# A change to a kernel

A Trainium2 kernel in Tile. Each change is traced through the code before it is run; then its result is given, and at the end why.

## The inputs

From the reference program:

~~~python
kernel_name = 'mk_gps_d4_gnn_r32_3acf6d'
~~~

The reference program's inputs, by name, type and shape:

~~~text
x: float32 [3125, 256]
src: int32 [50000]
dst: int32 [50000]
edge_weight: float32 [50000]
node_vec: float32 [3125]
L0_gnn_weight: float32 [256, 256]
L0_gnn_bias: float32 [256]
L0_mix_Wq: float32 [256, 256]
L0_mix_bq: float32 [256]
L0_mix_Wk: float32 [256, 256]
L0_mix_bk: float32 [256]
L0_mix_Wv: float32 [256, 256]
L0_mix_bv: float32 [256]
L0_mix_Wo: float32 [256, 256]
L0_mix_bo: float32 [256]
L0_mix_W1: float32 [256, 1024]
L0_mix_b1: float32 [1024]
L0_mix_W2: float32 [1024, 256]
L0_mix_b2: float32 [256]
L0_mix_ln1_g: float32 [256]
L0_mix_ln1_b: float32 [256]
L0_mix_ln2_g: float32 [256]
L0_mix_ln2_b: float32 [256]
L0_ffn_Wr: float32 [256, 8]
L0_ffn_br: float32 [8]
L0_ffn_W1: float32 [8, 256, 256]
L0_ffn_b1: float32 [8, 256]
L0_ffn_g1: float32 [8, 256]
L0_ffn_be1: float32 [8, 256]
L0_ffn_m1: float32 [8, 256]
L0_ffn_v1: float32 [8, 256]
L0_ffn_W2: float32 [8, 256, 256]
L0_ffn_b2: float32 [8, 256]
L0_ffn_g2: float32 [8, 256]
L0_ffn_be2: float32 [8, 256]
L0_ffn_m2: float32 [8, 256]
L0_ffn_v2: float32 [8, 256]
L0_ffn_Wo: float32 [8, 256, 256]
L0_ffn_bo: float32 [8, 256]
L1_gnn_W1: float32 [512, 256]
L1_gnn_a_src1: float32 [1, 4, 128]
L1_gnn_a_dst1: float32 [1, 4, 128]
L1_gnn_b1: float32 [512]
L1_gnn_W2: float32 [256, 512]
L1_gnn_a_src2: float32 [1, 1, 256]
L1_gnn_a_dst2: float32 [1, 1, 256]
L1_gnn_b2: float32 [256]
L1_mix_kln_weight: float32 [8, 1, 32]
L1_mix_kln_bias: float32 [8, 1, 32]
L1_mix_vln_weight: float32 [8, 1, 32]
L1_mix_vln_bias: float32 [8, 1, 32]
L1_ffn_Wr: float32 [256, 8]
L1_ffn_W1s: float32 [256, 1024]
L1_ffn_b1s: float32 [1024]
L1_ffn_W2s: float32 [1024, 256]
L1_ffn_b2s: float32 [256]
L1_ffn_W1p: float32 [8, 256, 1024]
L1_ffn_b1p: float32 [8, 1024]
L1_ffn_W2p: float32 [8, 1024, 256]
L1_ffn_b2p: float32 [8, 256]
L2_gnn_W1: float32 [256, 256]
L2_gnn_a_src1: float32 [4, 64]
L2_gnn_a_dst1: float32 [4, 64]
L2_gnn_b1: float32 [256]
L2_gnn_W2: float32 [256, 256]
L2_gnn_a_src2: float32 [1, 256]
L2_gnn_a_dst2: float32 [1, 256]
L2_gnn_b2: float32 [256]
L2_mix_t: float32 [4]
L2_mix_w_qkv: float32 [256, 384]
L2_mix_mem_kv: float32 [2, 4, 32, 4]
L2_mix_w_out: float32 [128, 256]
L2_mix_b_out: float32 [256]
L2_mix_g_out: float32 [256]
L2_mix_g_pre: float32 [256]
L2_ffn_attention_mask: float32 [8, 1, 1, 128]
L2_ffn_wr: float32 [256, 1]
L2_ffn_br: float32 [1]
L2_ffn_w1: float32 [256, 1024]
L2_ffn_b1: float32 [1024]
L2_ffn_w2: float32 [1024, 256]
L2_ffn_b2: float32 [256]
L3_gnn_gat_w: float32 [256, 256]
L3_gnn_gat_a_src: float32 [4, 64]
L3_gnn_gat_a_tgt: float32 [4, 64]
L3_gnn_gat_b: float32 [256]
L3_gnn_ln_local_g: float32 [256]
L3_gnn_ln_local_b: float32 [256]
L3_gnn_ln_global_g: float32 [256]
L3_gnn_ln_global_b: float32 [256]
L3_gnn_ln2_g: float32 [256]
L3_gnn_ln2_b: float32 [256]
L3_gnn_in_proj_w: float32 [512, 256]
L3_gnn_conv_w: float32 [256, 4]
L3_gnn_conv_b: float32 [256]
L3_gnn_x_proj_w: float32 [48, 256]
L3_gnn_dt_proj_w: float32 [256, 16]
L3_gnn_dt_proj_b: float32 [256]
L3_gnn_A_log: float32 [256, 16]
L3_gnn_D_param: float32 [256]
L3_gnn_out_proj_w: float32 [256, 256]
L3_gnn_wl: float32 [256, 256]
L3_gnn_wg: float32 [256, 256]
L3_gnn_ff1_w: float32 [512, 256]
L3_gnn_ff1_b: float32 [512]
L3_gnn_ff2_w: float32 [256, 512]
L3_gnn_ff2_b: float32 [256]
L3_mix_Wq: float32 [256, 256]
L3_mix_Wk: float32 [256, 256]
L3_mix_Wv: float32 [256, 256]
L3_mix_Wm: float32 [256, 256]
L3_mix_W1: float32 [512, 512]
L3_mix_W2: float32 [512, 256]
L3_mix_g1: float32 [256]
L3_mix_b1: float32 [256]
L3_mix_g2: float32 [256]
L3_mix_b2: float32 [256]
L3_ffn_gate_w: float32 [256, 8]
L3_ffn_gate_b: float32 [8]
L3_ffn_w1: float32 [8, 256, 1024]
L3_ffn_b1: float32 [8, 1024]
L3_ffn_w2: float32 [8, 1024, 256]
L3_ffn_b2: float32 [8, 256]
~~~

## The kernel

This version passes the check below. Parts that the changes do not touch are left out, as marked.

~~~python
from contextlib import ExitStack
from itertools import chain
import numpy as np
import concourse.bacc as bacc
import concourse.bass as bass
import concourse.tile as tile
from concourse import mybir
from concourse.bass_utils import run_bass_kernel_spmd
from concourse.masks import make_identity
F32 = mybir.dt.float32
BF16 = mybir.dt.bfloat16
I32 = mybir.dt.int32
# ... lines 13 to 15 left out
PSUM = bass.MemoryType.PSUM
DRAM = bass.MemoryType.DRAM
N = 3125
D = 256
E = 50000
P = 125
NT = N // P
# ... lines 23 to 25 left out
GW = GB * P
# ... lines 27 to 29 left out
WIN = 8
# ... lines 31 to 36 left out
SC = NB // P + 2
# ... lines 38 to 48 left out
MAXB = (2 * N + 8 * (BLK - 1)) // BLK
OFTEN = 29
CAP = 489
GROUPS = [(g, min(4, NT - g)) for g in range(0, NT, 4)]
# ... lines 53 to 65 left out
LISTS, LISTED = list_sizes()
LB = -(-LISTED // 128)
class Net:
    def __init__(self, tc, ins):
        self.tc, self.nc, self.ins = tc, tc.nc, ins
        self.flip = 0
    def pool(self, name, bufs=1, space=None, side=None):
# ... lines 73 to 78 left out
    def evac(self, out, in_):
        self.flip ^= 1
        if self.flip:
            self.nc.vector.tensor_copy(out, in_)
        else:
            self.nc.scalar.copy(out, in_)
# ... lines 85 to 147 left out
    def turn(self, psum, out, x, nt, chunks=KC, evac=None):
# ... lines 149 to 173 left out
    def begin(self, es):
# ... lines 175 to 178 left out
        self.ident = c.tile([128, 128], F32, name="ident")
        make_identity(nc, self.ident)
        self.X = c.tile([P, NT, D], F32, name="X")
# ... lines 182 to 187 left out
        self.earlier = c.tile([P, P], F32, name="earlier")
        nc.vector.tensor_scalar(self.earlier, self.diff, 0.0, None, op0=ALU.is_lt)
# ... lines 190 to 219 left out
    def marks(self, out, values, first, op=ALU.is_equal):
        p, k, w, _ = out.shape
# ... lines 222 to 233 left out
        self.sums = ExitStack()
# ... lines 235 to 254 left out
        self.tiles, self.places_in = q, r
# ... lines 256 to 261 left out
        ps = self.few.tile([128, 512], F32, name="few")
# ... lines 263 to 265 left out
            before = self.found2.tile([P, step // 2, TURNS + 1, 2], BF16, name="before")
# ... lines 267 to 275 left out
    def prepare_adjacency(self):
# ... lines 277 to 280 left out
        ps = self.few.tile([128, 512], F32, name="few")
# ... lines 282 to 298 left out
        more = self.dram.tile([2 * P, 2], F32, name="more")
        for k, (j0, j1, n, c, p) in enumerate(MORE):
# ... lines 301 to 309 left out
        at = tp.tile([P, SC], I32, name="at")
# ... lines 311 to 332 left out
                bank = self.banks.tile([128, 4, 128], F32, name="bank")
# ... lines 334 to 337 left out
        one = tp.tile([P, 1], F32, name="one")
        nc.vector.memset(one, 1.0)
        ps = self.few.tile([128, 512], F32, name="few")
# ... lines 341 to 361 left out
        ps = self.few.tile([128, 512], F32, name="few")
# ... lines 363 to 373 left out
    def prepare_lists(self):
# ... lines 375 to 387 left out
        at = tp.tile([128, LB], I32, name="l_at")
        nc.vector.tensor_copy(at, start)
# ... lines 390 to 392 left out
        for b in range(LB):
            self.gather(got[:, b].rearrange("p e k -> p (e k)"), self.records, at[:, b:b + 1])
# ... lines 395 to 412 left out
        bank = self.banks.tile([128, 4, 128], F32, name="bank")
        for k, what in enumerate((dest, held)):
            for b in range(LB):
                nc.tensor.transpose(bank[:, k * LB + b, :], what[:, b, :], self.ident)
# ... lines 417 to 424 left out
        one = tp.tile([128, 1], F32, name="l_one")
        nc.vector.memset(one, 1.0)
        ps = self.few.tile([128, 512], F32, name="few")
# ... lines 428 to 441 left out
    def edge_marks(self, pool, d, code, steps, place):
        nc = self.nc
        q0, n = LISTS[d]
        most = max(n for _, n in LISTS.values())
# ... lines 446 to 449 left out
        row = pool.tile([128, most * SLOT], BF16, name="l_row", bufs=2)
# ... lines 451 to 455 left out
    def fill_adjacency(self):
        nc = self.nc
        stretches = [(0, NB, 0)] + [(c * P + p, (j1 - j0) * n, k + 1)
                                    for k, (j0, j1, n, c, p) in enumerate(MORE)]
        marked = {}
        def marks_of(index):
            f, n, k = next(t for t in stretches if t[0] <= index < t[0] + t[1])
# ... lines 463 to 475 left out
        thick = max(j1 for _, j1, n, _, _ in MORE if n > 1)
        most = []
        for b0 in range(0, NB, CHUNK * BANK):
            n = min(CHUNK * BANK, NB - b0)
            block = self.blocks.tile([P, NT, CHUNK * BANK * FEW], F32, name="block")
            for j0 in range(b0, b0 + n, BANK):
                m = min(BANK, b0 + n - j0)
                bank = self.banks.tile([128, 4, 128], F32, name="bank")
                todo = [(j, j) for j in range(j0, j0 + m)]
                for f, t, k, c, p in MORE:
                    todo += [(j, c * P + p + (j - f) * k + i) for j in range(max(j0, f), min(j0 + m, t))
                             for i in range(k)]
                for i, (j, index) in enumerate(todo):
                    place, code = marks_of(index)
                    nc.tensor.matmul(bank[:P, j - j0, :P], place, code, start=(i == 0),
                                     stop=(i == len(todo) - 1), skip_group_check=True)
                o = (j0 - b0) * FEW
# ... lines 493 to 495 left out
            for part in (slice(0, EVEN), slice(EVEN, P)):
                stores.append(nc.sync.dma_start(rows[part, :, b0 * FEW:(b0 + n) * FEW],
                                                block[part, :, :n * FEW]))
            if b0 < thick:
                most.append(self.kept.tile([P, 1], F32, name=f"most{len(most)}"))
                nc.vector.tensor_reduce(most[-1], block[:, :, :min(n, thick - b0) * FEW], axis=AX.XY, op=ALU.max)
                if b0 + n >= thick:
# ... lines 503 to 505 left out
                    nc.tensor.transpose(ps[:1, :P], most[-1], self.ident[:P, :P])
# ... lines 507 to 511 left out
        self.apart(stores, "other destinations, or other sources")
    def any_adjacency(self):
        nc, tc = self.nc, self.tc
        with ExitStack() as es:
# ... lines 516 to 521 left out
            nc.sync.dma_start(si, self.ins["src"].rearrange("(p c) -> p c", p=P))
            nc.sync.dma_start(di, self.ins["dst"].rearrange("(p c) -> p c", p=P))
# ... lines 524 to 540 left out
            wt = ap.tile([P, (2 * WIN - 1) * P], F32, name="wt")
            nc.vector.memset(wt[:, :(WIN - 1) * P], 1.0)
            nc.vector.memset(wt[:, WIN * P:], 1024.0)
            mid = wt[:, (WIN - 1) * P:WIN * P]
            nc.vector.tensor_scalar(mid, self.diff, 0.0, 1024.0, op0=ALU.is_gt, op1=ALU.mult)
            nc.vector.tensor_add(mid, mid, self.earlier)
            sums = ap.tile([P, EC], F32, name="sums")
# ... lines 548 to 551 left out
            windows = [[] for _ in range(EC // WIN)]
            for c0 in range(0, EC, step):
                for w0 in range(c0, c0 + step, WIN):
                    ps = pp.tile([128, WIN // 4, 512], F32, name="ps_key")
                    for j in range(WIN):
                        nc.tensor.transpose(ps[:P, j // 4, j % 4 * P:(j % 4 + 1) * P],
                                            key[:, w0 + j:w0 + j + 1].to_broadcast([P, P]),
                                            self.ident[:P, :P])
                    for j in range(WIN):
                        scr = wp.tile([P, WIN // 4, 4 * P], F32, name="scr")
                        nc.vector.scalar_tensor_tensor(
                            scr, ps[:P, :, :4 * P], key[:, w0 + j:w0 + j + 1],
                            wt[:, (WIN - 1 - j) * P:(2 * WIN - 1 - j) * P].rearrange("p (b f) -> p b f", f=4 * P),
                            op0=ALU.is_equal, op1=ALU.mult, accum_out=sums[:, w0 + j:w0 + j + 1])
                cs = slice(c0, c0 + step)
# ... lines 567 to 570 left out
                for c in range(c0, c0 + step):
# ... lines 572 to 576 left out
                    if w < EC // WIN - 1:
                        for other in windows[w]:
                            tc.declare_no_dep(st.ins, other.ins, reason="cells of one window differ")
                    for other in windows[w - 1] if w else ():
                        tc.add_manual_dep(st.ins, other.ins.name, mybir.DependencyInfo(
# ... lines 582 to 584 left out
    def layer_input(self, pool=None, xn=None, xnt=None, pp=None):
# ... lines 586 to 588 left out
        with self.pool("li", 2) as wp, ExitStack() as es:
            pp = pp or es.enter_context(self.pool("li_ps", 4, PSUM))
            for g, n in GROUPS:
                self.normed(wp, xn[:, g:g + n, :], self.X[:, g:g + n, :], n, 1e-5, "li")
                self.turn(pp, xnt[:, :, g * P:(g + n) * P], xn[:, g:g + n, :], n)
# ... lines 594 to 604 left out
    def hidden_steps(self, psum, out, w1, xt, chunks, func, bias=None, scale=None):
        nt = xt[0].shape[-1]
        for f in range(chunks):
            ps = psum.tile([128, 512], F32, name="ps_hidden", tag="mm")
# ... lines 609 to 616 left out
    def outward_steps(self, psum, ht, w2, chunks, n, use, bias=None):
        for j0 in range(0, n, 2):
            ps = psum.tile([128, 512], F32, name="ps_out", tag="mm")
            for j in range(j0, min(j0 + 2, n)):
                y = ps[:P, (j - j0) * D:(j - j0 + 1) * D]
# ... lines 622 to 624 left out
            for j in range(j0, min(j0 + 2, n)):
                use(j, ps[:P, (j - j0) * D:(j - j0 + 1) * D])
            yield
    def attention_keys(self, wp, prefix, xnt, biased, banks):
        nc = self.nc
        kvs = wp.tile([128, KC, 132], F32, name="kvs")
        with ExitStack() as es:
# ... lines 632 to 636 left out
            for k, name in enumerate(("Wk", "Wv")):
                nc.sync.dma_start(wkv[:, :, k * D:(k + 1) * D],
                                  self.ins[prefix + name].rearrange("(c p) m -> p c m", p=128))
            more = []
            if biased:
# ... lines 642 to 646 left out
                more = [(ones, bkv)]
            acc = ap.tile([128, KC, 256], F32, name="kv")
            for i in range(NT):
                ps = pp.tile([128, 512], F32, name="ps_kv", tag="mm")
                self.product(ps[:P, :], [xnt[:, c, i * P:(i + 1) * P] for c in range(KC)] + [a for a, _ in more],
                             [wkv[:, c, :] for c in range(KC)] + [b for _, b in more])
# ... lines 653 to 668 left out
    def attention_queries(self, qp, pp, xs, wq, kvs, n):
# ... lines 670 to 682 left out
        self.turn(pp, att[:, :, :w], o[:, :n, :], n, evac=nc.scalar.copy)
# ... lines 684 to 700 left out
    def probabilities(self, pool, psum, xnt, wr, br=None, p=None, g=0, n=NT):
        nc = self.nc
        if p is None:
            p = pool.tile([P, NT, 8], F32, name="prob")
        ps = psum.tile([128, 512], F32, name="ps_router", tag="mm")
# ... lines 706 to 712 left out
        else:
            nc.vector.tensor_add(part, logits, br[:, None, :].to_broadcast([P, n, 8]))
        m = pool.tile([P, n], F32, name="prob_m")
        nc.vector.tensor_reduce(m, part, axis=AX.X, op=ALU.max)
        nc.vector.tensor_sub(part, part, m[:, :, None].to_broadcast([P, n, 8]))
        nc.scalar.activation(part, part, AF.Exp)
        nc.vector.tensor_reduce(m, part, axis=AX.X, op=ALU.add)
# ... lines 720 to 737 stand in the diff
        with ExitStack() as es:
            wp = es.enter_context(self.pool("m0_w"))
            kp = es.enter_context(self.pool("m0", 2))
            wo = self.weight(wp, "L0_mix_Wo")
            w1 = self.weight(wp, "L0_mix_W1")
            w2 = self.weight(wp, "L0_mix_W2")
            b1 = self.cols(wp, "L0_mix_b1")
            g1, c1, g2, c2 = (self.rows(wp, "L0_mix_" + k) for k in ("ln1_g", "ln1_b", "ln2_g", "ln2_b"))
            g1t, c1t = (wp.tile([128, KC], F32, name=k) for k in ("ln1_gt", "ln1_bt"))
            for t, k in ((g1t, "ln1_g"), (c1t, "ln1_b")):
                nc.sync.dma_start(t, self.ins["L0_mix_" + k].rearrange("(c p) -> p c", p=128))
            bo, b2 = (self.parts(wp, "L0_mix_" + k) for k in ("bo", "b2"))
# ... lines 750 to 756 left out
            def front(g, n, into):
# ... lines 758 to 771 left out
                self.turn(pp, att[:, :, :w], o[:, :n, :], n, evac=nc.scalar.copy)
# ... lines 773 to 780 left out
                yield from self.outward_steps(pp, att, wo, KC, n, first, (ones, bo))
# ... lines 782 to 793 left out
            yield from front(*GROUPS[0], got)
            for k, (g, n) in enumerate(GROUPS):
                w = n * P
                y = got.pop()
                more = front(*GROUPS[k + 1], got) if k + 1 < len(GROUPS) else iter(())
# ... lines 799 to 803 left out
                for work in (tail, more, tail, more):
                    next(work, None)
# ... lines 806 to 811 left out
                for f, _ in enumerate(self.hidden_steps(pp, h[:, :, :w], w1, [x1t[:, c, :w] for c in range(KC)], 8,
                                                        AF.Relu, b1)):
                    if f in (2, 4, 6, 7):
                        next(more, None)
                    yield
                self.through(more)
# ... lines 818 to 821 left out
        pre = pool.tile([P, NT], F32, name="pre")
        self.nc.vector.tensor_scalar(pre, self.outdeg, 1.0, None, op0=ALU.max)
        self.rsqrt(pool, pre, pre, "pre")
        return w, pre
    def l0_gnn_project(self, pool, xnt, w, pre, pp):
        nc = self.nc
        h = [pool.tile([P, NT, D + 1], BF16, name=f"h0{k}") for k in range(3)]
        with self.pool("g0p_k", 3) as kp:
            for k in range(3):
                nc.gpsimd.memset(h[k][:, :, D:D + 1], float(k == 0))
            for g, n in GROUPS:
# ... lines 833 to 843 left out
    def l0_rest(self, h, rest):
        nc = self.nc
        with ExitStack() as es:
# ... lines 847 to 849 left out
            for g in range(NG):
                acc = [pp.tile([128, 512], F32, name=f"rest{b}") for b in range(GB)]
                for s in range(NT):
# ... lines 853 to 856 left out
                    more = ap.tile([P, GW], BF16, name="rmore")
                    nc.vector.tensor_sub(more, a, few)
                    for b in range(GB):
                        for k in range(3):
                            nc.tensor.matmul(acc[b][:P, :D + 1], more[:, b * P:(b + 1) * P], h[k][:, s, :],
# ... lines 862 to 867 left out
    def l0_gnn(self, project, rest, xnt, tp):
        nc = self.nc
        with ExitStack() as es:
# ... lines 871 to 876 left out
            for g in range(NG):
# ... lines 878 to 903 left out
                for b0, n in ((0, 3), (3, 2)):
# ... lines 905 to 907 left out
                    self.turn(tp, xnt[:, :, i * P:(i + n) * P], x[:, :n, :], n)
# ... lines 909 to 914 left out
    def l0_ffn(self, lp, xnt, arrive):
        nc = self.nc
        pre = "L0_ffn_"
        with ExitStack() as es:
            sp = es.enter_context(self.pool("f0"))
            wp = es.enter_context(self.pool("f0_w", 2))
            kp = es.enter_context(self.pool("f0_k", 2))
            pp = es.enter_context(self.pool("f0_ps", 4, PSUM))
            wr = self.weight(sp, pre + "Wr")
            br = self.rows(sp, pre + "br")
            prob = sp.tile([P, NT, 8], F32, name="prob")
            turns = [[GROUPS[0]], [GROUPS[-1], GROUPS[1]]] + [[group] for group in GROUPS[2:-1]]
            def route(turn):
# ... lines 928 to 934 stand in the diff
                s = sp.tile(list(v.shape), F32, name="bn_s" + k)
                nc.vector.tensor_scalar(v, v, 1e-3, None, op0=ALU.add)
                self.rsqrt(sp, s, v, "bn" + k)
                nc.vector.tensor_mul(s, s, g)
                nc.vector.tensor_sub(b, b, m)
                nc.vector.tensor_mul(b, b, s)
                nc.vector.tensor_add(b, b, be)
# ... lines 942 to 945 left out
            tiles = iter(LISTS)
            beside = iter(())
            for turn in turns:
                for e in range(8):
                    w1 = self.weight(wp, pre + "W1", view=self.ins[pre + "W1"][e])
                    w2 = self.weight(wp, pre + "W2", view=self.ins[pre + "W2"][e])
                    wo = self.weight(wp, pre + "Wo", view=self.ins[pre + "Wo"][e])
                    ce = slice(e * KC, (e + 1) * KC)
                    for g, n in turn:
# ... lines 955 to 957 left out
                        self.hidden(pp, h1[:, :, :w], w1, [xnt[:, c, g * P:g * P + w] for c in range(KC)],
                                    KC, AF.Relu, bias[0][:, ce], scale[0][:, ce])
                        self.hidden(pp, h2[:, :, :w], w2, [h1[:, c, :w] for c in range(KC)],
                                    KC, AF.Relu, bias[1][:, ce], scale[1][:, ce])
                        def use(j, ps):
                            x = self.X[:, g + j, :]
                            nc.vector.scalar_tensor_tensor(x, ps, prob[:, g + j, e:e + 1], x,
# ... lines 965 to 972 stand in the diff
                        if d is not None:
                            self.edge_marks(mk, d, *needs)
                    if e == 5 and turn is not turns[-1]:
                        route(turns[turns.index(turn) + 1])
                self.through(beside)
                beside = chain.from_iterable(arrive(pp, g, n) for g, n in turn)
            self.through(beside)
    def layer0(self):
        over = ExitStack()
        with self.under_way:
# ... lines 983 to 985 left out
            for k, _ in enumerate(self.l0_mix(self.xnt0)):
                if k in (6, 18):
                    next(lists, None)
                for _ in range(2 if k >= NT and k % 3 else 1):
                    next(fill, None)
# ... lines 991 to 1014 left out
        ends = GROUPS[0][0], GROUPS[-2][0] + GROUPS[-2][1] - 1
# ... lines 1016 to 1037 left out
    def project_steps(self, pool, xnt, prefix, wname, heads, names, tag, listed=False, weights=None):
        nc = self.nc
        m = self.ins[prefix + wname].shape[-1]
# ... lines 1041 to 1067 left out
    def edge_max(self, mp, rp, pp, top, al, heads, loops):
        nc = self.nc
        for g in range(NG):
# ... lines 1071 to 1085 left out
            for h in range(heads):
                for b0 in range(0, GB, 3):
                    n = min(3, GB - b0)
                    ps = pp.tile([128, 512], F32, name="ps_run")
                    for b in range(n):
                        nc.tensor.transpose(ps[:P, b * P:(b + 1) * P],
                                            run[:, h, (b0 + b) * P:(b0 + b + 1) * P],
                                            self.ident[:P, :P])
# ... lines 1094 to 1108 left out
    def gat_sum(self, h, al, c, heads, width, loops, use, spare=2):
        nc = self.nc
        per = min(512 // (width + 1), heads)
        banks = -(-GB * heads // per)
        with ExitStack() as es:
# ... lines 1114 to 1124 left out
            for g in range(NG):
# ... lines 1126 to 1138 left out
                def logits(s):
                    a = ap.tile([P, GW], F32, name="a")
                    self.load_edges(a, self.adj_rows(), s, g)
                    if loops and s // GB == g:
                        blk = a[:, (s % GB) * P:(s % GB + 1) * P]
                        nc.gpsimd.tensor_add(blk, blk, self.ident[:P, :P])
# ... lines 1145 to 1167 left out
    def gat_spans(self, pool, al, heads, listed=False):
# ... lines 1169 to 1176 left out
        with self.pool("sp_ps", 2, PSUM) as pp:
            for k0 in range(0, 2 * heads, 4):
                n = min(4, 2 * heads - k0)
                ps = pp.tile([128, 512], F32, name="ps_ext", tag="mm")
                for j in range(n):
                    nc.tensor.transpose(ps[:P, j * P:(j + 1) * P],
                                        ext[:, k0 + j:k0 + j + 1].to_broadcast([P, P]), self.ident[:P, :P])
# ... lines 1184 to 1194 left out
    def gat(self, h, al, heads, width, loops, use, eps=0.0):
# ... lines 1196 to 1212 left out
    def gat_factors(self, sp, far, al, heads, out=None):
# ... lines 1214 to 1216 left out
        pre = sp.tile([P, NT, heads], F32, name="gpre")
# ... lines 1218 to 1220 left out
        nc.scalar.activation(pre, over, AF.Exp, scale=0.2)
        nc.scalar.activation(over if out is None else out, over, AF.Exp, scale=0.8)
# ... lines 1223 to 1228 left out
    def gat_lists(self, far, full, h, al, heads, width, loops, use, plan):
        nc = self.nc
        groups, first, batch, flight, piece = plan
        one = width + 1
# ... lines 1233 to 1235 left out
        per = min(512 // one, heads)
        begin = sum(n for _, n in groups)
        lists = {d: LISTS[d] for d in range(begin, NT)}
        most = max(n for _, n in lists.values())
        with ExitStack() as es:
            sp = es.enter_context(self.pool("gl"))
            over = full[:, :, cells:]
            mine, _, pre = self.gat_factors(sp, far, al, heads, over)
# ... lines 1244 to 1253 left out
            banks = max(-(-n * heads // per) for _, n in groups)
            table = self.dram.tile([N, cells + heads], F32, name=f"list_rows{heads}_{width}_{loops}")
            waiting, active, jobs = [], [], []
            def advance():
                for job in active[::-1]:
                    if next(job, self) is self:
                        active.remove(job)
                if waiting:
                    job = waiting.pop(0)
                    if next(job, self) is not self:
                        active.append(job)
                if jobs:
                    job = jobs.pop(0)
                    if next(job, self) is not self:
                        jobs.insert(1, job)
            def given(more):
                for job in more:
                    next(job)
                jobs.extend(more)
            def edges(s, i0, n):
                a = ap.tile([P, n * P], F32, name="a")
                self.halves(nc.sync, a, self.adj_rows()[s * P:(s + 1) * P, i0 * P:(i0 + n) * P])
                if loops and i0 <= s < i0 + n:
                    blk = a[:, (s - i0) * P:(s - i0 + 1) * P]
                    nc.vector.tensor_add(blk, blk, self.ident[:P, :P])
# ... lines 1279 to 1311 left out
            def by_tile(sums, j, i, den=None):
                ps = pp.tile([128, 512], F32, name="ps_sum", tag="mm")
                for k in range(sums.shape[1]):
                    nc.tensor.transpose(ps[:P, k * 128:(k + 1) * 128], sums[:, k, j * P:(j + 1) * P], self.ident)
# ... lines 1316 to 1368 left out
                x = op.tile([P, heads, one], F32, name="sums")
# ... lines 1370 to 1444 left out
            for k, (d, j0) in enumerate(batches):
# ... lines 1446 to 1470 left out
                at = marks[:, j0 % piece:j0 % piece + m, :]
# ... lines 1472 to 1487 left out
                        x = op.tile([128, pairs, P], F32, name="sums", bufs=3)
# ... lines 1489 to 1504 left out
    def gat_products(self, far, h, al, heads, width, loops, use):
        nc = self.nc
        per = min(512 // (width + 1), heads)
        banks = -(-GB * heads // per)
        with ExitStack() as es:
# ... lines 1510 to 1534 left out
            for g in range(NG):
# ... lines 1536 to 1542 left out
                for s in range(NT):
                    a = ap.tile([P, GW], F32, name="a")
                    self.load_edges(a, self.adj_rows(), s, g)
                    if loops and s // GB == g:
                        blk = a[:, (s % GB) * P:(s % GB + 1) * P]
                        nc.vector.tensor_add(blk, blk, self.ident[:P, :P])
# ... lines 1549 to 1567 left out
                for job in jobs:
                    next(job)
            while jobs:
                advance()
    def sums_by_feature(self, es, mine, over, h, weigh, heads, width, loops, use):
        nc = self.nc
        pairs = heads // 2
        most = max(n for _, n in COLUMNS) * P
# ... lines 1576 to 1580 left out
        pp = es.enter_context(self.pool("gf_ps", 2, PSUM))
        def tile_work(sums, j, i):
            js = slice(j * P, (j + 1) * P)
            ps = pp.tile([128, 512], F32, name="ps_sum", tag="mm")
            for k in range(pairs + 1):
                nc.tensor.transpose(ps[:P, k * 128:(k + 1) * 128], sums[:, k, js], self.ident)
# ... lines 1587 to 1591 left out
        def advance():
            for job in active[::-1]:
                if next(job, self) is self:
                    active.remove(job)
            if waiting:
                job = waiting.pop(0)
                if next(job, self) is not self:
                    active.append(job)
        for i0, n in COLUMNS:
# ... lines 1601 to 1610 left out
            for s in range(NT):
                a = ap.tile([P, most], F32, name="a")
                self.halves(nc.sync, a[:, :w], self.adj_rows()[s * P:(s + 1) * P, i0 * P:i0 * P + w])
                if loops and i0 <= s < i0 + n:
                    blk = a[:, (s - i0) * P:(s - i0 + 1) * P]
                    nc.vector.tensor_add(blk, blk, self.ident[:P, :P])
# ... lines 1617 to 1640 left out
            sums = op.tile([128, pairs + 1, most], F32, name="sums")
# ... lines 1642 to 1683 left out
    def outcome(steps):
        while True:
            try:
                next(steps)
# ... lines 1688 to 1690 left out
    def through(steps):
        for _ in steps or ():
            pass
    def elu(self, pool, x, tag, bufs=None):
# ... lines 1695 to 1701 left out
    def last_weights(self, pool, prefix, wide):
        chunks = wide // 128
        w2 = pool.tile([128, chunks, D + 2], F32, name="w2a")
        self.nc.sync.dma_start(w2[:, :, :D], self.ins[prefix + "W2"].rearrange("(c p) m -> p c m", p=128))
# ... lines 1706 to 1709 left out
    def gat_heads(self, weights, h, al, h2, al2, heads, width, loops, eps):
# ... lines 1711 to 1717 left out
        with ExitStack() as es:
            kp = es.enter_context(self.pool("tg_k", 2))
            nc.gpsimd.memset(h2[:, :, :, D:D + 1], 1.0)
            def use1(pp, i, acc, eps):
# ... lines 1722 to 1727 left out
                for k in range(chunks):
                    nc.tensor.transpose(ps[:, k * P:(k + 1) * P], x[:, k * 128:(k + 1) * 128],
                                        self.ident[:P, :P])
# ... lines 1731 to 1738 left out
    def gat_last(self, prefix, h2, al2, loops, eps, xn, xnt):
        nc = self.nc
        with ExitStack() as es:
# ... lines 1742 to 1745 left out
            def use2(pp, i, acc, eps):
# ... lines 1747 to 1753 left out
                if whole:
                    g = i // GB * GB
                    self.centred(kp, xn[:, g:g + GB, :], self.X[:, g:g + GB, :], GB, "li")
                    for b0, n in ((0, 3), (3, 2)):
                        yield
                        self.turn(pp, xnt[:, :, (g + b0) * P:(g + b0 + n) * P], xn[:, g + b0:g + b0 + n, :], n,
                                  evac=nc.scalar.copy)
# ... lines 1761 to 1764 left out
        pre = "L1_mix_"
# ... lines 1766 to 1770 left out
    def l1_arrive(self, pp, g, n, first, last, xnt, kp, acc, gains):
        nc = self.nc
        kw, kb, vw, vb = gains
        X, out = self.X[:, g:g + n, :], kp.tile([P, 4, D], F32, name="xn")[:, :n, :]
# ... lines 1775 to 1777 left out
        self.turn(pp, xnt[:, :, g * P:(g + n) * P], out, n)
# ... lines 1779 to 1807 left out
        for j in range(n):
            for c in range(KC):
                cs = slice(c * 128, (c + 1) * 128)
# ... lines 1811 to 1844 left out
    def l1_ffn(self, given):
        nc = self.nc
        pre = "L1_ffn_"
        with ExitStack() as es:
# ... lines 1849 to 1857 left out
            with ExitStack() as es2:
                ip = es2.enter_context(self.pool("f1_i"))
                wide = ip.tile([P, NT, D + 4], F32, name="XN")
                xn = wide[:, :, :D]
                xnt = ip.tile([128, KC, N], F32, name="XNT")
# ... lines 1863 to 1870 left out
                b1s = self.cols(ip, pre + "b1s")
                b2s = self.rows(ip, pre + "b2s")
                wr = self.weight(ip, pre + "Wr")
# ... lines 1874 to 1876 left out
                prob = self.probabilities(ip, pp, xnt, wr)
                rank = self.ranks(ip, prob)
# ... lines 1879 to 1882 left out
                    h = kp.tile([128, 8, 4 * P], F32, name="hs")
                    self.hidden(pp, h[:, :, :w], w1, [xnt[:, c, g * P:g * P + w] for c in range(KC)],
                                8, AF.Gelu, b1s)
                    return h
                ready = shared_hidden(*GROUPS[0])
                self.l1_route(ip, pp, prob, rank, put, wide[:, :, D + 1:], number, owner, filled)
                self.apart([self.scatter(rows, put[k][:, i:i + 1], wide[:, i, :])
# ... lines 1890 to 1902 stand in the diff
                other = ep.tile([P, MAXB, 2], F32, name="other")
                self.tc.keep_in_program_order(nc.vector.tensor_tensor(other, first, e, op=ALU.is_equal))
                nc.vector.tensor_mul(two[0], other, w0)
                nc.vector.tensor_scalar(other, other, 0.0, None, op0=ALU.is_equal)
                nc.vector.tensor_mul(w1_, other, w1_)
                nc.vector.tensor_add(two[0], two[0], w1_)
# ... lines 1909 to 1914 left out
                self.through(more)
# ... lines 1916 to 1918 left out
            def load(b):
# ... lines 1920 to 1925 left out
                for t, name in ((w1, "W1p"), (w2, "W2p")):
                    nc.sync.dma_start(t, self.ins[pre + name][bass.ds(e, 1)].rearrange(
                        "o (c p) m -> p (o c) m", p=128))
                nc.sync.dma_start(b1, self.ins[pre + "b1p"][bass.ds(e, 1)].rearrange("o p f -> p (o f)"))
                return x, w1, w2, b1
            def block(b, x, w1, w2, b1):
                xt = kp.tile([128, KC, BLK], F32, name="xbt")
                self.turn(pp, xt, x, 2, evac=nc.scalar.copy)
# ... lines 1934 to 1951 left out
            self.apart(stores, "rows of all pairs differ")
# ... lines 1953 to 1962 left out
    def l1_route(self, pool, psum, prob, rank, put, ends, number, owner, filled):
        nc = self.nc
        first = pool.tile([P, NT, 8], F32, name="first")
        both = pool.tile([P, NT, 8], F32, name="both")
        nc.vector.tensor_scalar(first, rank, 0.0, None, op0=ALU.is_equal)
        nc.vector.tensor_scalar(both, rank, 2.0, None, op0=ALU.is_lt)
        nc.vector.tensor_mul(prob, prob, both)
        total = pool.tile([P, NT], F32, name="total")
        nc.vector.tensor_reduce(total, prob, axis=AX.X, op=ALU.add)
        nc.vector.reciprocal(total, total)
        nc.vector.tensor_mul(prob, prob, total[:, :, None].to_broadcast([P, NT, 8]))
# ... lines 1974 to 1978 left out
        within = psum.tile([128, 512], F32, name="ps_within", tag="mm")
        whole = psum.tile([128, 512], F32, name="ps_whole", tag="mm")
# ... lines 1981 to 1989 left out
        more = pool.tile([P, 8, NT // 2 + 1], F32, name="more")
        nc.vector.tensor_tensor(more, off[:, NT, :, None].to_broadcast([P, 8, NT // 2 + 1]),
# ... lines 1992 to 1994 left out
        nc.vector.tensor_reduce(count, more, axis=AX.X, op=ALU.add)
# ... lines 1996 to 1998 left out
        turns = pool.tile([P, MAXB], F32, name="turns")
        nc.gpsimd.iota(turns, pattern=[[1, MAXB]], base=0, channel_multiplier=0,
                       allow_small_or_imprecise_dtypes=True)
        past = pool.tile([P, MAXB, 8], F32, name="past")
        nc.vector.tensor_tensor(past, turns[:, :, None].to_broadcast([P, MAXB, 8]),
# ... lines 2004 to 2015 left out
        nc.vector.tensor_mul(t, first, turns[:, None, :8].to_broadcast([P, NT, 8]))
        nc.vector.tensor_reduce(ends[:, :, 0], t, axis=AX.X, op=ALU.add)
        for k, chosen in enumerate((first, both)):
# ... lines 2019 to 2022 left out
            nc.vector.tensor_mul(t, prob, chosen)
# ... lines 2024 to 2039 left out
        pre = "L1_gnn_"
# ... lines 2041 to 2056 left out
    def l2_mix(self, ip, project):
        nc = self.nc
        pre = "L2_mix_"
        with ExitStack() as es:
            xn = ip.tile([P, NT, D], F32, name="XN")
            xnt = ip.tile([128, KC, N], F32, name="XNT")
# ... lines 2063 to 2068 left out
            nc.sync.dma_start(wout, self.ins[pre + "w_out"])
            gp = self.cols(wp, pre + "g_pre")
            bo = self.parts(wp, pre + "b_out")
# ... lines 2072 to 2075 left out
            nc.sync.dma_start(mem, self.ins[pre + "mem_kv"].rearrange("k h d m -> (h d) k m"))
# ... lines 2077 to 2083 left out
            def arrive(g, n):
# ... lines 2085 to 2098 left out
                self.turn(pp, xnt[:, :, g * P:(g + n) * P], out, n)
# ... lines 2100 to 2127 left out
            def projected(count):
                for _ in range(count):
                    try:
                        next(steps)
                    except StopIteration as end:
                        result.append(end.value)
            def turned(g, n, qv):
                self.turn(pp, qt[:, None, g * P:(g + n) * P], qv, n, 1)
            r = arrive(*GROUPS[0])
            projected(1)
            for i, (g, n) in enumerate(GROUPS):
                later = arrive(*GROUPS[i + 1]) if i + 1 < len(GROUPS) else None
# ... lines 2140 to 2150 left out
            nc.tensor.transpose(ps[:, :P], kmax[:, 0], self.ident[:P, :P])
# ... lines 2152 to 2155 left out
            nc.tensor.transpose(ps[:, :128], km[:, 0:1].to_broadcast([128, 128]), self.ident)
# ... lines 2157 to 2160 left out
            for t in range(2):
                ps = pp.tile([128, 512], F32, name="ps_mem", tag="mm")
                nc.tensor.transpose(ps[:4, :128], mem[:, t, :], self.ident)
# ... lines 2164 to 2169 left out
            for g, n in GROUPS:
# ... lines 2171 to 2180 left out
            nc.tensor.transpose(ps[:, :128], ctx, self.ident)
# ... lines 2182 to 2185 left out
            both = wp.tile([128, D], F32, name="both")
            nc.vector.tensor_copy(both, ps[:, :D])
            for g, n in GROUPS:
# ... lines 2189 to 2195 left out
                self.outward(pp, qt[:, None, g * P:(g + n) * P], both[:, None, :], 1, n, use, (ones, bo))
# ... lines 2197 to 2203 left out
    def places(self, pool, psum, rank, key, before):
        nc = self.nc
        row = pool.tile([P, NT, P], F32, name="place_row")
        self.spread(psum, [(row[:, g:g + n, :], [key[:, g + j:g + j + 1] for j in range(n)])
                           for g, n in GROUPS])
# ... lines 2209 to 2225 left out
    def l2_ffn(self, given):
        nc = self.nc
        pre = "L2_ffn_"
        with ExitStack() as es:
# ... lines 2230 to 2245 left out
            wt = sp.tile([P, NT], F32, name="wt")
            rank = sp.tile([P, NT], F32, name="rank")
            nc.vector.tensor_scalar(wt, ps[:P, :NT], br, None, op0=ALU.add)
            with self.pool("f2_p") as qp:
                self.places(qp, pp, rank, wt, ALU.is_gt)
            chosen = max(1, N // 2)
            chosen = chosen - 1 if chosen > 1 else 1
            nc.vector.scalar_tensor_tensor(wt, rank, float(chosen), wt, op0=ALU.is_lt, op1=ALU.mult)
# ... lines 2254 to 2267 left out
        pre = "L2_gnn_"
# ... lines 2269 to 2286 left out
        pre = "L3_mix_"
# ... lines 2288 to 2335 left out
        pre = "L3_gnn_"
# ... lines 2337 to 2389 left out
    def l3_mamba(self, xs, ys, beside):
        nc = self.nc
        pre = "L3_gnn_"
        S = 16
        with ExitStack() as es:
# ... lines 2395 to 2482 left out
                both = kp.tile([2 * S, 4 * P], F32, name="both", tag="low", bufs=1)
# ... lines 2484 to 2535 left out
            for k, (g, n) in enumerate(GROUPS):
# ... lines 2537 to 2539 left out
                more = first_part(*GROUPS[k + 1], now) if k + 1 < len(GROUPS) else iter(())
# ... lines 2541 to 2615 left out
    def peak(self, keep, pool, pk, al, heads):
        nc = self.nc
        far, near = self.gat_spans(keep, al, heads, True)
        K = PEAKS
# ... lines 2620 to 2627 left out
        both = pool.tile([P, NT, heads], F32, name="both", tag="pk_full")
        nc.vector.tensor_add(both, own, far[:, None, :heads].to_broadcast([P, NT, heads]))
        nc.vector.tensor_reduce(bound, both, axis=AX.X, op=ALU.max)
# ... lines 2631 to 2644 left out
        ps = bank()
# ... lines 2646 to 2652 left out
        sums = pool.tile([P, K + 1], F32, name="pk_sums")
# ... lines 2654 to 2660 left out
        ps = bank()
        nc.tensor.matmul(ps[:1, :K + 1], unit[:, :1], sums, start=True, stop=True)
        nc.tensor.matmul(ps[:K, 64:65], sums[:, :K], unit[:, :1], start=True, stop=True)
        row = pool.tile([1, K + 1], F32, name="pk_row")
        nc.vector.tensor_copy(row, ps[:1, :K + 1])
        at, column = pool.tile([1, K], I32, name="pk_at"), pool.tile([K, 1], I32, name="pk_col")
# ... lines 2667 to 2686 left out
        ps = bank()
# ... lines 2688 to 2695 left out
        ps = bank()
# ... lines 2697 to 2706 left out
    def apart(self, stores, reason):
# ... lines 2708 to 2710 left out
    def l3_join(self, rows, local, rank, ys, wide, xnt, lp, buf):
        nc = self.nc
        pre = "L3_gnn_"
        with ExitStack() as es:
# ... lines 2715 to 2730 left out
            def halves_of(g, n, y, xn):
# ... lines 2732 to 2737 left out
                at = kp.tile([128, KC, 4 * P], F32, name="at", bufs=3)
# ... lines 2739 to 2815 left out
    def l3_router(self, qp, lp, wide, xnt, buf):
        nc = self.nc
        pre = "L3_ffn_"
# ... lines 2819 to 2832 left out
        before = qp.tile([P, 8], F32, name="before")
        nc.vector.memset(before, 0.0)
        prob = qp.tile([P, NT, 8], F32, name="prob")
# ... lines 2836 to 2851 left out
            one, off = (qp.tile([P, n, 8], F32, name=k + str(t0)) for k in ("one", "off"))
# ... lines 2853 to 2889 left out
    def l3_ffn(self, buf, ybuf, lp):
        nc = self.nc
        pre = "L3_ffn_"
        with ExitStack() as es:
# ... lines 2894 to 2904 left out
            tiles = [min(P, CAP - r) for r in range(0, CAP, P)]
# ... lines 2906 to 2993 left out
def kernel(**inputs):
    nc = bacc.Bacc("TRN2", target_bir_lowering=False, num_devices=1)
    arrays, ins = {}, {}
    for name, a in layout(inputs).items():
        arrays[f"in_{name}"] = a
        ins[name] = nc.dram_tensor(f"in_{name}", a.shape, mybir.dt.from_np(a.dtype),
# ... lines 3000 to 3005 left out
~~~

## The check

Each version is built for the chip and then run in the instruction-level simulator with its race detector on. The run must end, and the outputs must be finite and agree with the reference within bounds. A version can fail by a data race, a semaphore race, a deadlock, NaN or inf, wrong values, a read of memory that it has not written, or a refusal by the build. The simulator fills memory that was never written with NaN and refuses most reads of bytes that still belong to an earlier tile. Tile gives a tile its slot at its first write; tiles of one tag take their slots in the order in which the code first writes them, while other ready work may be reordered; a deadlock over slots is found when the kernel is built.

## Change 1, to the kernel above

~~~diff
--- before.py
+++ after.py
@@ -720,18 +720,25 @@
         nc.vector.reciprocal(m, m)
         nc.vector.tensor_mul(part, part, m[:, :, None].to_broadcast([P, n, 8]))
         return p
-    def expert_bias(self, pool, psum, w, name, tiles):
-        nc = self.nc
-        b = pool.tile([8, D], F32, name=name)
-        nc.sync.dma_start(b, self.ins[name])
-        for i in tiles:
+    def expert_bias(self, pool, psum, w, name, groups):
+        nc = self.nc
+        b = pool.tile([32 * 3 + 8, D], F32, name=name)
+        for j in range(4):
+            nc.sync.dma_start(b[32 * j:32 * j + 8], self.ins[name])
+        apart = pool.tile([P, 4, 32], F32, name="wt_apart")
+        nc.gpsimd.memset(apart, 0.0)
+        for g, n in groups:
+            nc.vector.tensor_copy(apart[:, :n, :8], w[:, g:g + n, :])
             ps = psum.tile([128, 512], F32, name="ps_wt", tag="mm")
-            nc.tensor.transpose(ps[:8, :P], w[:, i, :], self.ident[:P, :P])
-            wt = pool.tile([8, P], F32, name="wt", bufs=2)
-            self.evac(wt, ps[:8, :P])
-            ps = psum.tile([128, 512], F32, name="ps_eb", tag="mm")
-            nc.tensor.matmul(ps[:P, :D], wt, b, start=True, stop=True)
-            nc.vector.tensor_add(self.X[:, i, :], self.X[:, i, :], ps[:P, :D])
+            nc.tensor.transpose(ps[:n * 32, :P], apart[:, :n, :].rearrange("p i e -> p (i e)"),
+                                self.ident[:P, :P])
+            wt = pool.tile([128, P], F32, name="wt", bufs=2)
+            self.evac(wt[:n * 32], ps[:n * 32, :P])
+            for j in range(n):
+                at = slice(32 * j, 32 * j + 8)
+                ps = psum.tile([128, 512], F32, name="ps_eb", tag="mm")
+                nc.tensor.matmul(ps[:P, :D], wt[at], b[at], start=True, stop=True)
+                nc.vector.tensor_add(self.X[:, g + j, :], self.X[:, g + j, :], ps[:P, :D])
             yield
     def l0_mix(self, xnt):
         nc = self.nc
@@ -928,7 +935,7 @@
                 for g, n in turn:
                     self.probabilities(kp, pp, xnt, wr, br, prob, g, n)
             route(turns[0])
-            more = self.expert_bias(sp, pp, prob, pre + "bo", [g + j for turn in turns for g, n in turn for j in range(n)])
+            more = self.expert_bias(sp, pp, prob, pre + "bo", [group for turn in turns for group in turn])
             scale, bias = [], []
             for k in ("1", "2"):
                 b, g, be, m, v = (self.cols(sp, pre + t + k) for t in ("b", "g", "be", "m", "v"))
@@ -965,8 +972,7 @@
                                                            op0=ALU.mult, op1=ALU.add)
                         self.outward(lp, h2, wo, KC, n, use)
                         if e == 1:
-                            for _ in range(n):
-                                next(more)
+                            next(more)
                     next(beside, None)
                     if e % 2:
                         d = next(tiles, None)
@@ -1890,13 +1896,15 @@
                             for i in range(NT) for k in range(2)], "all pairs' rows differ")
                 ends = ep.tile([P, 2 * MAXB, 4], F32, name="ends")
                 self.halves(nc.gpsimd, ends, rows[:, D:].rearrange("(q p) c -> p q c", p=P))
-                more = self.expert_bias(ip, pp, prob, pre + "b2p", range(NT))
+                more = self.expert_bias(ip, pp, prob, pre + "b2p", GROUPS)
                 for g, n in GROUPS:
                     h = ready if g == 0 else shared_hidden(g, n)
                     def use(j, ps):
                         x = self.X[:, g + j, :]
                         nc.vector.tensor_add(x, x, ps)
                     self.outward(pp, h, w2, 8, n, use)
+                    if g:
+                        next(more)
                 who, first, w0, w1_ = (ends[:, :, k].rearrange("p (b j) -> p b j", j=2) for k in range(4))
                 e = number[:, :, None].to_broadcast([P, MAXB, 2])
                 two = [t.rearrange("p (b j) -> p b j", j=2) for t in (part, own)]
~~~

### Trace

1. The hunks, in order.
- Hunk 1, `expert_bias`: `b` grows from [8, D] to [104, D], filled by four `nc.sync` DMAs at partitions 0, 32, 64, 96. New SBUF tile `apart` [125, 4, 32], zeroed by GpSimd. Per group: one VectorE copy, one transpose into `ps_wt` (tag "mm"), one evacuation into `wt` [128, 125] with bufs=2, then n matmuls on 8-partition slices, each into its own `ps_eb` tile (tag "mm"), and n adds into `self.X`. One `yield` per group.
- Hunk 2, `l0_ffn`: passes the groups in turn order instead of tile numbers.
- Hunk 3, `l0_ffn`: one `next(more)` at `e == 1` per group instead of n.
- Hunk 4, `l1_ffn`: passes `GROUPS`, and adds `if g: next(more)` after each `outward`.

2. Shapes. NT = 3125 // 125 = 25, so GROUPS = (0,4), (4,4), ..., (20,4), (24,1), seven groups. `b[32*j:32*j+8]` covers partitions 0-7, 32-39, 64-71, 96-103; the last ends exactly at the tile's 104. Source and destination are both [8, 256] F32, so no cast is asked of the sync queue. For n = 4 the transpose input is [125, 128], the identity slice [125, 125], the output `ps[:128, :125]`: 500 bytes per partition, inside one bank. For n = 1 the input is [125, 32] and the output `ps[:32, :125]`. The rearrange "p i e -> p (i e)" merges steps 32 and 1 with inner count 32, which is contiguous for any n. All sizes fit.

3. Written before read. Does anything read unwritten bytes? `nc.gpsimd.memset(apart, 0.0)` writes all of `apart`, in SBUF, which GpSimd may write. The copy then fills `apart[:, :n, :8]`. The transpose writes every PSUM partition that `self.evac(wt[:n * 32], ps[:n * 32, :P])` reads. The matmuls read `wt[at]` with `at` ending at 32(n-1)+8, below n*32, and `b[at]`, which are the four DMA'd slices; the gaps such as `b[8:32]` are never read. In `l0_ffn` the order is (0,4), (24,1), (4,4): the n = 1 trip leaves rows 1-3 of `apart` stale from group 0, but it reads only `apart[:, :1, :]`. Each read has its writer under the same name.

4. Values. After the transpose, partition 32j+e of `wt` holds `w[:, g+j, e]`. The matmul `wt[at].T @ b[at]` contracts the 8 experts and gives [125, 256], the same product as the old per-tile one, added to `X[:, g + j, :]`. Each has `start=True, stop=True` in a fresh tile, so no accumulation bit is shared.

5. Operand positions. Is a matmul whose operands start at partition 32, 64 or 96 legal? For j = 0..3 both `wt[at]` and `b[at]` start at 32j, and the output starts at partition 0. The Trainium skill, page "TensorE: Matmul & The Clock Gate", states that the tile row follows the start partition of both operands, at 0, 32, 64 or 96, and reports four K=32 row tiles measured running together. The two operands agree at every j, K = 8 fits a 32-row strip, and the 125 output partitions start at column 0. The same page warns that quadrant 3 has a hardware bug and is unsupported, but it says so of the bus that feeds the high column group, in the `xbus_sel` table. The call passes no tile position; the rule stated is met by the slices themselves. The j = 3 matmul is legal by what is stated.

6. PSUM banks. The Trainium skill, page "PSUM — Partial Sum Buffer", warns that TensorE writes from different row tiles into one bank collide. The four matmuls use row tiles 0, 32, 64, 96. Do two share a bank while in flight? `ps = psum.tile([128, 512], F32, name="ps_eb", tag="mm")` stands inside the j loop, and each tile is 2 KiB per partition, a whole bank. With `f0_ps` at 4 slots and `ps_wt` in slot a, j = 0, 1, 2 can take three other slots, and j = 3 needs a freed one. `ps_wt` is freed after the evacuation, which every `ps_eb` matmul already follows through `wt`. An earlier `ps_eb` slot is freed only after its `tensor_add`, which follows its matmul's completion. Either way the bank's previous matmul has finished.

7. Slots. Can "mm" deadlock? `ps_wt` is released by the evacuation, which needs a `wt` slot; with bufs=2 that needs the matmuls of the group two trips back, written earlier in code. Each `ps_eb` is released by an add on `X` that depends only on earlier code. `outward` has returned before `next(more)`, so it holds no tile whose reader comes later. In `l1_ffn` the depth of `pp` is left out; the chain above needs only one free slot at a time. `apart` has one slot and is rewritten per group; the copy follows the previous transpose's read as an ordinary tracked dependency.

8. Counts in `l0_ffn`. `turns` = [(0,4)], [(24,1),(4,4)], then (8,4), (12,4), (16,4), (20,4): seven groups, seven `next(more)` calls, seven yields, in the same order as the list passed. No call meets an exhausted generator. Is `prob` ready? `route(turns[0])` precedes the first, and `route(...)` for the next turn runs at `e == 5` of the previous turn, before that turn's `e == 1`; it covers every group of the turn.

9. Counts in `l1_ffn`. `if g:` holds for g = 4, 8, ..., 24: six calls, which run groups 0, 4, 8, 12, 16, 20. Group (24,1) remains, and `self.through(more)` runs it. Lines 1909 to 1914 are left out. The bias work for six groups moves earlier: does it read the right `prob`? `l1_route` normalises `prob` before the loop, and the printed lines between the loop and `through(more)` write `other`, `two` and `w1_`, not `prob`. Does `X` still serve as an input? The shared expert reads `xnt`, and `use` already adds into `X` in this loop; adds commute up to rounding. At g = 4 the bias goes to tiles 0-3, one group behind, on rows whose add is already written.

10. Space. `b` stays 1024 bytes per partition, `wt` stays 2 × 500 bytes, and `apart` adds 512 bytes. In `l1_ffn` these tiles are first written earlier, within the same pool `ip`. The totals cannot be formed from the printed lines, and the growth is small.

11. Weighing. No unwritten read, count mismatch, bank conflict or slot cycle was found. The riskiest new access is the j = 3 matmul on `wt[96:104]` and `b[96:104]`; `at = slice(32 * j, 32 * j + 8)` applied to both operands keeps the start partitions equal and on an allowed value, and the per-j `ps_eb` tile keeps the row tiles in separate banks. A refusal at build of the partition-96 operands is the remaining risk. The version is expected to pass.

Verdict before the run: it passes the check (chance of passing: 66 in 100).

### Result

The version passed the check. It also gave the right result on a Trainium2 chip.

## Why change 1 passed

A near version failed with a data race:

~~~text
PsumBankConflict: PSUM bank conflict (core 0): PE WRITE(ps_eb_14513) and the earlier PE WRITE(ps_eb_14513) both use PSUM bank 4, partitions 0-31, and nothing orders them: the earlier instruction is PE instruction #8033 and engine PE is only synchronized with PE instructions through #8024. PSUM collision: two Tensor Engine matmuls from different row tiles (stationary operands at SBUF partitions 0 and 32, tiling mode 32x128) write the same PSUM bank quadrant (partitions 0-124 and 0-124) without ordering. The PE array runs different row tiles of one tiling mode concurrently; on trn2 this is NRT error 1004 (PSUM_COLLISION) at 4 or more fp32 columns per matmul and silently wrong sums at 1-2 colum [cut]
~~~

From that version to this one:

~~~diff
--- before.py
+++ after.py
@@ -735,12 +735,9 @@
             wt = pool.tile([128, P], F32, name="wt", bufs=2)
             self.evac(wt[:n * 32], ps[:n * 32, :P])
-            for j0 in range(0, n, 2):
-                m = min(2, n - j0)
+            for j in range(n):
+                at = slice(32 * j, 32 * j + 8)
                 ps = psum.tile([128, 512], F32, name="ps_eb", tag="mm")
-                for j in range(m):
-                    at = slice(32 * (j0 + j), 32 * (j0 + j) + 8)
-                    nc.tensor.matmul(ps[:P, j * D:(j + 1) * D], wt[at], b[at], start=True, stop=True)
-                x = self.X[:, g + j0:g + j0 + m, :]
-                nc.vector.tensor_add(x, x, ps[:P, :m * D].rearrange("p (i d) -> p i d", d=D))
+                nc.tensor.matmul(ps[:P, :D], wt[at], b[at], start=True, stop=True)
+                nc.vector.tensor_add(self.X[:, g + j, :], self.X[:, g + j, :], ps[:P, :D])
             yield
     def l0_mix(self, xnt):
~~~

The place most open to failure is the set of bias matmuls in `expert_bias`. With `at = slice(32 * j, 32 * j + 8)`, `wt[at]` and `b[at]` start at partitions 0, 32, 64 and 96, so each matmul of a group runs in a different row tile, and all write PSUM partitions 0-124.

The deciding rule is in the Trainium skill, page "PSUM — Partial Sum Buffer": TensorE writes from different row tiles must not reach one bank at the same time, and software has to order them. The message states the same rule.

The line that keeps it is `ps = psum.tile([128, 512], F32, name="ps_eb", tag="mm")` inside `for j in range(n):`. Each matmul gets a 2 KiB tile, a whole bank, and a slot is handed on only after its `tensor_add`, which follows the matmul.

The near version allocated one `ps_eb` per pair `j0` and wrote `ps[:P, j * D:(j + 1) * D]` twice: 2 × 256 fp32 columns in one bank. The message names two PE writes to `ps_eb_14513`, bank 4, stationary operands at partitions 0 and 32: the pair at `j0 = 0`. Disjoint columns did not help, and nothing ordered #8033 before the later write.

The trace in hindsight. Step 6 decided it: it named the row-tile bank rule and closed it with the per-`j` `ps_eb` allocation, which the near version makes only once per pair `j0`. The simulator pass and the right result on the chip settle the doubt of steps 5 and 11 about operands at partition 96, and the space doubt of step 10. Several steps rested partly on left-out lines: step 7 on the depth of `pp` in `l1_ffn` and the body of `outward`, step 9 on the lines before `self.through(more)`, step 10 on the pool totals.

To carry over. When a change packs small-K matmuls at operand start partitions 0, 32, 64 and 96, check that each row tile writes its own PSUM tile of a whole bank; disjoint columns of one bank do not keep unordered row tiles apart.
